# Complete first version of a raw-Bass spectral-mixing layer: truncated forward DFT, block-diagonal complex MLP, inverse DFT through a DRAM spill, and split-precision channel fusion

A Trainium2 kernel in raw Bass, reviewed for correctness before it was run.

## The reference

~~~python
import numpy as np
import jax
import jax.numpy as jnp
def _softmax(x, axis=-1):
    return jax.nn.softmax(x, axis=axis)
def _gelu(x):
    return jax.nn.gelu(x, approximate=True)
def _silu(x):
    return jax.nn.silu(x)
def _sigmoid(x):
    return jax.nn.sigmoid(x)
def _layernorm(x, axis=-1, eps=1e-5):
    m = jnp.mean(x, axis=axis, keepdims=True)
    v = jnp.var(x, axis=axis, keepdims=True)
    return (x - m) / jnp.sqrt(v + eps)
def _scatter_add(tgt, idx, src, axis=0):
    return tgt.at[idx].add(src)
def _segment_sum(src, seg, n):
    return jax.ops.segment_sum(src, seg, n)
kernel_name = 'mk_conv_seq_d1_conv_nchw512_aa349c'
def setup_inputs(seed: int = 0):
    np.random.seed(seed)
    _w = jnp.asarray
    def _rec_inputs():
        import jax
        import jax.numpy as jnp
        _gk = jax.random.key(seed)
        x = -0.000125 + 0.9999 * jax.random.normal(jax.random.fold_in(_gk, 1), (4, 512, 128, 128), jnp.float32)
        return x
    x = _rec_inputs()
    def _L0_conv_setup():
        import jax, jax.numpy as jnp
        import numpy as np
        DIM = 512
        NB = 8
        BS = DIM // NB
        MODES = (64, 33)
        LAM = 0.01
        B, H, W = (4, 128, 128)
        def _complex_linear(zr, zi, wr, wi, br, bi):
            yr = jnp.einsum('bhwni,nij->bhwnj', zr, wr) - jnp.einsum('bhwni,nij->bhwnj', zi, wi) + br
            yi = jnp.einsum('bhwni,nij->bhwnj', zr, wi) + jnp.einsum('bhwni,nij->bhwnj', zi, wr) + bi
            return (yr, yi)
        def _softshrink(y, lam):
            return jnp.sign(y) * jnp.maximum(jnp.abs(y) - lam, 0.0)
        key = jax.random.key(seed)
        ks = jax.random.split(key, 10)
        f32 = jnp.float32
        return {'x': jax.random.normal(ks[0], (B, DIM, H, W), dtype=f32), 'w1_real': jax.random.normal(ks[1], (NB, BS, BS), dtype=f32) * 0.02, 'w1_imag': jax.random.normal(ks[2], (NB, BS, BS), dtype=f32) * 0.02, 'b1_real': jax.random.normal(ks[3], (NB, BS), dtype=f32) * 0.02, 'b1_imag': jax.random.normal(ks[4], (NB, BS), dtype=f32) * 0.02, 'w2_real': jax.random.normal(ks[5], (NB, BS, BS), dtype=f32) * 0.02, 'w2_imag': jax.random.normal(ks[6], (NB, BS, BS), dtype=f32) * 0.02, 'b2_real': jax.random.normal(ks[7], (NB, BS), dtype=f32) * 0.02, 'b2_imag': jax.random.normal(ks[8], (NB, BS), dtype=f32) * 0.02, 'fuse_w': jax.random.normal(ks[9], (DIM, DIM), dtype=f32) * 0.02}
    _L0_conv_all = _L0_conv_setup()
    _L0_conv_in = {k: v for k, v in _L0_conv_all.items() if k in ('w1_real', 'w1_imag', 'b1_real', 'b1_imag', 'w2_real', 'w2_imag', 'b2_real', 'b2_imag', 'fuse_w', )}
    del _L0_conv_all
    return {
        "x": x,
        "L0_conv_w1_real": _L0_conv_in["w1_real"],
        "L0_conv_w1_imag": _L0_conv_in["w1_imag"],
        "L0_conv_b1_real": _L0_conv_in["b1_real"],
        "L0_conv_b1_imag": _L0_conv_in["b1_imag"],
        "L0_conv_w2_real": _L0_conv_in["w2_real"],
        "L0_conv_w2_imag": _L0_conv_in["w2_imag"],
        "L0_conv_b2_real": _L0_conv_in["b2_real"],
        "L0_conv_b2_imag": _L0_conv_in["b2_imag"],
        "L0_conv_fuse_w": _L0_conv_in["fuse_w"],
    }
def reference(x, L0_conv_w1_real, L0_conv_w1_imag, L0_conv_b1_real, L0_conv_b1_imag, L0_conv_w2_real, L0_conv_w2_imag, L0_conv_b2_real, L0_conv_b2_imag, L0_conv_fuse_w):
    import jax
    import jax.numpy as jnp
    def _L0_conv_ref(x, w1_real, w1_imag, b1_real, b1_imag, w2_real, w2_imag, b2_real, b2_imag, fuse_w):
        import jax, jax.numpy as jnp
        import numpy as np
        DIM = 512
        NB = 8
        BS = DIM // NB
        MODES = (64, 33)
        LAM = 0.01
        B, H, W = (4, 128, 128)
        def _complex_linear(zr, zi, wr, wi, br, bi):
            yr = jnp.einsum('bhwni,nij->bhwnj', zr, wr) - jnp.einsum('bhwni,nij->bhwnj', zi, wi) + br
            yi = jnp.einsum('bhwni,nij->bhwnj', zr, wi) + jnp.einsum('bhwni,nij->bhwnj', zi, wr) + bi
            return (yr, yi)
        def _softshrink(y, lam):
            return jnp.sign(y) * jnp.maximum(jnp.abs(y) - lam, 0.0)
        b, c, h, w = x.shape
        Z = jnp.fft.rfft2(x, axes=(-2, -1), norm='ortho')
        Hf, Wf = (Z.shape[-2], Z.shape[-1])
        Zr = jnp.transpose(Z.real.reshape(b, NB, BS, Hf, Wf), (0, 3, 4, 1, 2))
        Zi = jnp.transpose(Z.imag.reshape(b, NB, BS, Hf, Wf), (0, 3, 4, 1, 2))
        hr, hi = _complex_linear(Zr, Zi, w1_real, w1_imag, b1_real, b1_imag)
        hr = jax.nn.gelu(hr, approximate=False)
        hi = jax.nn.gelu(hi, approximate=False)
        yr, yi = _complex_linear(hr, hi, w2_real, w2_imag, b2_real, b2_imag)
        yr = _softshrink(yr, LAM)
        yi = _softshrink(yi, LAM)
        m1, m2 = (min(MODES[0], Hf), min(MODES[1], Wf))
        mask = jnp.zeros((Hf, Wf), dtype=bool).at[:m1, :m2].set(True)[None, :, :, None, None]
        Zr_out = jnp.where(mask, yr, Zr)
        Zi_out = jnp.where(mask, yi, Zi)
        Zr_out = jnp.transpose(Zr_out, (0, 3, 4, 1, 2)).reshape(b, c, Hf, Wf)
        Zi_out = jnp.transpose(Zi_out, (0, 3, 4, 1, 2)).reshape(b, c, Hf, Wf)
        y = jnp.fft.irfft2(Zr_out + 1j * Zi_out, s=(h, w), axes=(-2, -1), norm='ortho')
        y = jnp.einsum('oc,bchw->bohw', fuse_w, y)
        return x + y
    def _gn(v, G=32, eps=1e-5):
        B_, C_, H_, W_ = v.shape
        g = v.reshape(B_, G, C_ // G, H_, W_)
        m = jnp.mean(g, axis=(2, 3, 4), keepdims=True)
        s = jnp.var(g, axis=(2, 3, 4), keepdims=True)
        return ((g - m) / jnp.sqrt(s + eps)).reshape(v.shape)
    def _ln_c(v, eps=1e-6):
        m = jnp.mean(v, axis=1, keepdims=True)
        s = jnp.var(v, axis=1, keepdims=True)
        return (v - m) / jnp.sqrt(s + eps)
    def _ln_t(v, eps=1e-5):
        m = jnp.mean(v, axis=-1, keepdims=True)
        s = jnp.var(v, axis=-1, keepdims=True)
        return (v - m) / jnp.sqrt(s + eps)
    def _to_tokens(v):
        B_, C_, H_, W_ = v.shape
        return v.reshape(B_, C_, H_ * W_).transpose(0, 2, 1)
    def _from_tokens(t, like):
        B_, C_, H_, W_ = like.shape
        return t.transpose(0, 2, 1).reshape(B_, C_, H_, W_)
    x = _L0_conv_ref(x, L0_conv_w1_real, L0_conv_w1_imag, L0_conv_b1_real, L0_conv_b1_imag, L0_conv_w2_real, L0_conv_w2_imag, L0_conv_b2_real, L0_conv_b2_imag, L0_conv_fuse_w)
    return x
_drawn_inputs = setup_inputs
def setup_inputs(seed=0):
    import zlib
    import numpy as np
    out = dict(_drawn_inputs(seed))
    spreads = {}
    factors = {'L0_conv_w1_real': 8.0,
     'L0_conv_w1_imag': 8.0,
     'L0_conv_b1_real': 8.0,
     'L0_conv_b1_imag': 8.0,
     'L0_conv_w2_real': 8.0,
     'L0_conv_w2_imag': 8.0,
     'L0_conv_b2_real': 8.0,
     'L0_conv_b2_imag': 8.0}
    for name, (base, spread) in spreads.items():
        noise = np.random.default_rng([zlib.crc32(name.encode()), seed]).standard_normal(out[name].shape)
        drawn = base * np.exp(spread * noise) if base else spread * noise
        out[name] = jnp.asarray(drawn.astype(out[name].dtype))
    for name, factor in factors.items():
        out[name] = (out[name] * factor).astype(out[name].dtype)
    return out
~~~

## The kernel

A first version; none has passed the check yet.

The kernel rewrites the reference as out = x + fuse(x + irfft2(d)), where d = MLP(Z) − Z on the 64×33 retained modes, so the untouched modes are never transformed. For each image, four 128-channel blocks run 56 PE jobs each through a four-deep ring of PSUM bank pairs. The half-inverted modes are spilled to DRAM, and a tiled second phase finishes the inverse along W and applies the fusion matrix. Fusion uses float32r operands split into high and low parts; all five engines run their own loops, ordered by monotonic semaphores.

~~~python
import concourse.bass as bass
from concourse import mybir
from contextlib import ExitStack
B, C, H, W = 4, 512, 128, 128
NB, BS = 8, 64
KH, KW = 64, 33
LAM = 0.01
P = 128
CB = C // P
R2 = 2 * KW
XC = 8
XB = 4
S1_JOBS = P // 8
S2_JOBS = KH // 8
HC = 8
L_JOBS = KH // HC
T_JOBS = (KW + 7) // 8
I1_KW = 3
I1_JOBS = KW // I1_KW
ECH = 3
TH = 4
TP = TH * W
TILES = H // TH
UN = 4
def job_order():
    jobs = [("s1", j) for j in range(S1_JOBS)] + [("s2", j) for j in range(S2_JOBS)]
    jobs.append(("l1", 0))
    for j in range(1, L_JOBS):
        jobs += [("l1", j), ("l2", j - 1)]
    jobs.append(("l2", L_JOBS - 1))
    jobs += [("t", j) for j in range(T_JOBS)] + [("i1", j) for j in range(I1_JOBS)]
    return jobs
JOBS = job_order()
NJ = len(JOBS)
AT = {job: k for k, job in enumerate(JOBS)}
assert NJ % 4 == 0
def spectral_mix(nc, x, w1r, w1i, w2r, w2i, bias, fuse_t, const, out, spill):
    fp32 = mybir.dt.float32
    fp32r = mybir.dt.float32r
    ALU = mybir.AluOpType
    ACT = mybir.ActivationFunctionType
    x_rows = x.rearrange("b (k c) h w -> (b k) h c w", c=P)
    x_pix = x.rearrange("b (k c) h w -> b c k (h w)", c=P)
    out_pix = out.rearrange("b (k c) h w -> b c k (h w)", c=P)
    spill_r = spill.rearrange("b h m c -> b m h c")
    with ExitStack() as ctx:
        def sb(name, shape, dt=fp32):
            return ctx.enter_context(nc.sbuf_tensor(name, shape, dt))
        def sem(name):
            return ctx.enter_context(nc.semaphore(name))
        cst = sb("cst", [P, 772])
        f_h, f_wr, f_wi = cst[:, 0:128], cst[:, 128:194], cst[:, 194:260]
        g_hr, g_hi, g_w, ident = cst[:, 260:388], cst[:, 388:516], cst[0:R2, 516:644], cst[:, 644:772]
        fuse_hi = sb("fuse_hi", [P, CB, C], fp32r)
        fuse_lo = sb("fuse_lo", [P, CB, C], fp32r)
        mlp_w = sb("mlp_w", [P, 6, P])
        mlp_b = sb("mlp_b", [P, 4])
        xin = sb("xin", [P, XB, XC, W])
        zero = sb("zero", [P, P])
        spill_mark = sb("spill_mark", [P, 1])
        big = sb("big", [P, P * P])
        A = big[:, :].rearrange("p (c k) -> p c k", c=P)
        xt = big[:, 0:4 * CB * TP].rearrange("p (n k q) -> p n k q", n=4, k=CB)
        et = big[0:R2, 4 * CB * TP:6 * CB * TP].rearrange("p (n h c) -> p n h c", n=2, h=TH)
        ot = big[:, 6 * CB * TP:8 * CB * TP].rearrange("p (n k q) -> p n k q", n=2, k=CB)
        modes = sb("modes", [P, 2, KH, KW])
        u = modes[:, :, :, :].rearrange("p r a b -> p (r a b)")[:, 0:2 * CB * TP].rearrange("p (n q) -> p n q", q=TP)
        modes_v = modes[:, :, :, :].rearrange("p r h m -> p r (h m)")
        modes_k = modes[:, :, :, :].rearrange("p r h m -> p (r h) m")
        fuse_raw = big[:, 0:CB * C].rearrange("p (k o) -> p k o", k=CB)
        hid = sb("hid", [P, 2, 2, HC * KW])
        yt = sb("yt", [P, 2, 2, HC * KW])
        clip = sb("clip", [P, 2, HC * KW])
        ymz = sb("ymz", [P, 2, 2, HC * KW])
        V = sb("V", [P, KW, P])
        E = sb("E", [P, ECH, 2, I1_KW * P])
        u_hi = sb("u_hi", [P, 2, CB, TP], fp32r)
        u_lo = sb("u_lo", [P, 2, CB, TP], fp32r)
        ps = ctx.enter_context(nc.psum_tensor("ps", [P, 8, 512], fp32))
        def bank(k, half):
            return ps[:, 2 * (k % 4) + half, :]
        cst_in, fuse_in = sem("cst_in"), sem("fuse_in")
        fuse_hi_ready, fuse_lo_ready = sem("fuse_hi_ready"), sem("fuse_lo_ready")
        zeroed = sem("zeroed")
        w_in, b_in, wneg_ready = sem("w_in"), sem("b_in"), sem("wneg_ready")
        xin_in = [sem(f"xin_in{n}") for n in range(XB)]
        job_done = sem("job_done")
        evac = {n: sem(n) for n in ("a_act", "a_dve", "z_act", "z_dve", "h_act", "y_act",
                                    "v_act", "v_dve", "e_act", "e_dve")}
        PER = {"a_act": S1_JOBS, "a_dve": S1_JOBS, "z_act": S2_JOBS, "z_dve": S2_JOBS, "h_act": L_JOBS,
               "y_act": L_JOBS, "v_act": T_JOBS, "v_dve": T_JOBS - 1, "e_act": I1_JOBS, "e_dve": I1_JOBS}
        clip_ready, ymz_ready, d_ready = sem("clip_ready"), sem("ymz_ready"), sem("d_ready")
        spilled = [sem(f"spilled{n}") for n in range(ECH)]
        image_spilled = sem("image_spilled")
        xt_in = [sem(f"xt_in{n}") for n in range(4)]
        et_in = [sem(f"et_in{n}") for n in range(2)]
        i2_done, mix_done = sem("i2_done"), sem("mix_done")
        u_ready, uhi_ready, ulo_ready, out_ready = sem("u_ready"), sem("uhi_ready"), sem("ulo_ready"), sem("out_ready")
        stored = [sem(f"stored{n}") for n in range(2)]
        block = ctx.enter_context(nc.Block())
        def chunks_of(n):
            return len(range(n, I1_JOBS, ECH))
        def tile_bodies(eng, b, body):
            body(0, True, False)
            with eng.Fori(1, TILES // UN - 1) as q:
                body(q, False, False)
            body(TILES // UN - 1, False, True)
        @block.sync
        def _(sp):
            sp.dma_start(cst[:, :], const).then_inc(cst_in, 16)
            sp.dma_start(fuse_raw, fuse_t.rearrange("(k c) o -> c k o", c=P)).then_inc(fuse_in, 16)
            def load_chunk(g, j):
                sp.dma_start(xin[:, j % XB, :, :], x_rows[g, :, j * XC:(j + 1) * XC, :]).then_inc(xin_in[j % XB], 16)
            def load_rows(g, last):
                for j in range(XB, S1_JOBS if last else S1_JOBS + XB):
                    sp.wait_ge(job_done, g * NJ + (j - XB + 1))
                    load_chunk(g + j // S1_JOBS, j % S1_JOBS)
            with sp.Fori(0, B) as b:
                for j in range(XB):
                    load_chunk(b * CB, j)
                with sp.Fori(0, CB - 1) as cb:
                    load_rows(b * CB + cb, False)
                load_rows(b * CB + (CB - 1), True)
                sp.wait_ge(image_spilled, b + 1)
                def load_tiles(q, first, last):
                    for n in range(UN):
                        m = (b * TILES) + (q * UN + n)
                        if not first:
                            sp.wait_ge(out_ready, m * CB - (UN - 1) * CB)
                        sp.dma_start(xt[:, n, :, :], x_pix[b, :, :, bass.ds(q * (UN * TP) + n * TP, TP)]).then_inc(xt_in[n], 16)
                        if not first or n >= 2:
                            sp.wait_ge(i2_done, m * CB - CB)
                        sp.dma_start(et[:, n % 2, :, :], spill_r[b, :, bass.ds(q * (UN * TH) + n * TH, TH), :]).then_inc(et_in[n % 2], 16)
                tile_bodies(sp, b, load_tiles)
        @block.tensor
        def _(pe):
            mm = nc.tensor.matmul
            def slot_free(g, k):
                if k < 4:
                    return
                stage, j = JOBS[k - 4]
                if stage == "s1":
                    pe.wait_ge(evac["a_act"], g * S1_JOBS + (j + 1))
                    pe.wait_ge(evac["a_dve"], g * S1_JOBS + (j + 1))
                elif stage == "s2":
                    pe.wait_ge(evac["z_act"], g * S2_JOBS + (j + 1))
                    pe.wait_ge(evac["z_dve"], g * S2_JOBS + (j + 1))
                elif stage == "l1":
                    pe.wait_ge(evac["h_act"], g * L_JOBS + (j + 1))
                elif stage == "l2":
                    pe.wait_ge(evac["y_act"], g * L_JOBS + (j + 1))
                elif stage == "t":
                    pe.wait_ge(evac["v_act"], g * T_JOBS + (j + 1))
                    pe.wait_ge(evac["v_dve"], g * (T_JOBS - 1) + min(j + 1, T_JOBS - 1))
                else:
                    pe.wait_ge(evac["e_act"], g * I1_JOBS + (j + 1))
                    pe.wait_ge(evac["e_dve"], g * I1_JOBS + (j + 1))
            pe.wait_ge(cst_in, 16)
            with pe.Fori(0, B) as b:
                with pe.Fori(0, CB) as cb:
                    g = b * CB + cb
                    for k, (stage, j) in enumerate(JOBS):
                        slot_free(g, k)
                        if stage == "s1":
                            pe.wait_ge(xin_in[j % XB], g * (S1_JOBS // XB * 16) + (j // XB + 1) * 16)
                            for i in range(8):
                                last = mm(bank(k, i // 4)[:, (i % 4) * P:(i % 4 + 1) * P],
                                          xin[:, j % XB, i, :], f_h, start=True, stop=True)
                        elif stage == "s2":
                            if j == 0:
                                pe.wait_ge(evac["a_act"], g * S1_JOBS + S1_JOBS)
                                pe.wait_ge(evac["a_dve"], g * S1_JOBS + S1_JOBS)
                            for i in range(8):
                                kh = 8 * j + i
                                o = bank(k, i // 4)[:, (i % 4) * R2:(i % 4 + 1) * R2]
                                mm(o, A[:, :, kh], f_wr, start=True, stop=False)
                                last = mm(o, A[:, :, KH + kh], f_wi, start=False, stop=True)
                        elif stage == "l1":
                            if j == 0:
                                pe.wait_ge(wneg_ready, g * 2 + 2)
                            pe.wait_ge(evac["z_act"], g * S2_JOBS + (j + 1))
                            pe.wait_ge(evac["z_dve"], g * S2_JOBS + (j + 1))
                            for ri, (wa, wb) in enumerate(((0, 2), (1, 0))):
                                o = bank(k, ri)[:, 0:HC * KW]
                                mm(o, mlp_w[:, wa, :], modes_v[:, 0, bass.ts(j, HC * KW)], start=True, stop=False)
                                last = mm(o, mlp_w[:, wb, :], modes_v[:, 1, bass.ts(j, HC * KW)], start=False, stop=True)
                        elif stage == "l2":
                            pe.wait_ge(evac["h_act"], g * L_JOBS + (j + 1))
                            for ri, (wa, wb) in enumerate(((3, 5), (4, 3))):
                                o = bank(k, ri)[:, 0:HC * KW]
                                mm(o, mlp_w[:, wa, :], hid[:, j % 2, 0, :], start=True, stop=False)
                                last = mm(o, mlp_w[:, wb, :], hid[:, j % 2, 1, :], start=False, stop=True)
                        elif stage == "t":
                            if j == 0:
                                pe.wait_ge(d_ready, g * L_JOBS + L_JOBS)
                            for i in range(min(8, KW - 8 * j)):
                                last = nc.tensor.transpose(bank(k, i // 4)[:, (i % 4) * P:(i % 4 + 1) * P],
                                                           modes_k[:, :, 8 * j + i], ident)
                        else:
                            tj = (I1_KW * (j + 1) - 1) // 8
                            pe.wait_ge(evac["v_act"], g * T_JOBS + (tj + 1))
                            pe.wait_ge(evac["v_dve"], g * (T_JOBS - 1) + min(tj + 1, T_JOBS - 1))
                            v = V[:, I1_KW * j:I1_KW * (j + 1), :]
                            mm(bank(k, 0)[:, 0:I1_KW * P], g_hr, v, start=True, stop=True)
                            last = mm(bank(k, 1)[:, 0:I1_KW * P], g_hi, v, start=True, stop=True)
                        last.then_inc(job_done, 1)
                    pe.wait_ge(evac["e_act"], g * I1_JOBS + I1_JOBS)
                    pe.wait_ge(evac["e_dve"], g * I1_JOBS + I1_JOBS)
                def inverse_w(m, n, first):
                    pe.wait_ge(et_in[n % 2], e_count(m, n))
                    for k in range(CB):
                        if not first:
                            pe.wait_ge(u_ready, m * CB - (CB - 1 - k))
                        for h in range(TH):
                            last = mm(ps[:, k, h * W:(h + 1) * W], et[:, n % 2, h, k * P:(k + 1) * P], g_w,
                                      start=True, stop=True)
                        last.then_inc(i2_done, 1)
                def e_count(m, n):
                    return m * 8 + (16 if n % 2 == 0 else 8)
                pe.wait_ge(fuse_hi_ready, 1)
                pe.wait_ge(fuse_lo_ready, 1)
                inverse_w(b * TILES, 0, True)
                def mix_tiles(q, first, last_body):
                    for n in range(UN):
                        m = (b * TILES) + (q * UN + n)
                        if not (last_body and n == UN - 1):
                            inverse_w(m + 1, n + 1, False)
                        for o in range(CB):
                            if not (first and n == 0):
                                pe.wait_ge(out_ready, m * CB - (CB - 1 - o))
                            for k in range(CB):
                                if o == 0:
                                    pe.wait_ge(uhi_ready, m * CB + (k + 1))
                                    pe.wait_ge(ulo_ready, m * CB + (k + 1))
                                w_hi, w_lo = fuse_hi[:, k, o * P:(o + 1) * P], fuse_lo[:, k, o * P:(o + 1) * P]
                                mm(ps[:, CB + o, :], w_hi, u_hi[:, n % 2, k, :], start=(k == 0), stop=False)
                                mm(ps[:, CB + o, :], w_hi, u_lo[:, n % 2, k, :], start=False, stop=False)
                                last = mm(ps[:, CB + o, :], w_lo, u_hi[:, n % 2, k, :], start=False, stop=(k == CB - 1))
                            last.then_inc(mix_done, 1)
                tile_bodies(pe, b, mix_tiles)
                pe.wait_ge(out_ready, (b + 1) * (TILES * CB))
        @block.scalar
        def _(act):
            act.wait_ge(fuse_in, 16)
            nc.scalar.activation(fuse_hi[:, :, :], fuse_raw, ACT.Copy).then_inc(fuse_hi_ready, 1)
            act.wait_ge(fuse_lo_ready, 1)
            with act.Fori(0, B) as b:
                with act.Fori(0, CB) as cb:
                    g = b * CB + cb
                    for k, (stage, j) in enumerate(JOBS):
                        act.wait_ge(job_done, g * NJ + (k + 1))
                        if stage == "s1":
                            nc.scalar.activation(A[:, 8 * j:8 * j + 4, :], bank(k, 0), ACT.Copy).then_inc(evac["a_act"], 1)
                        elif stage == "s2":
                            nc.scalar.activation(modes[:, :, 8 * j:8 * j + 4, :],
                                                 bank(k, 0)[:, 0:4 * R2].rearrange("p (h r m) -> p r h m", h=4, r=2),
                                                 ACT.Copy).then_inc(evac["z_act"], 1)
                        elif stage == "l1":
                            nc.scalar.activation(hid[:, j % 2, 0, :], bank(k, 0)[:, 0:HC * KW], ACT.Gelu, bias=mlp_b[:, 0:1])
                            nc.scalar.activation(hid[:, j % 2, 1, :], bank(k, 1)[:, 0:HC * KW], ACT.Gelu, bias=mlp_b[:, 1:2])\
                                .then_inc(evac["h_act"], 1)
                        elif stage == "l2":
                            if j >= 2:
                                act.wait_ge(clip_ready, g * L_JOBS + (j - 1))
                                act.wait_ge(ymz_ready, g * L_JOBS + (j - 1))
                            nc.scalar.activation(yt[:, j % 2, 0, :], bank(k, 0)[:, 0:HC * KW], ACT.Identity, bias=mlp_b[:, 2:3])
                            nc.scalar.activation(yt[:, j % 2, 1, :], bank(k, 1)[:, 0:HC * KW], ACT.Identity, bias=mlp_b[:, 3:4])\
                                .then_inc(evac["y_act"], 1)
                        elif stage == "t":
                            n = min(4, KW - 8 * j)
                            nc.scalar.activation(V[:, 8 * j:8 * j + n, :], bank(k, 0)[:, 0:n * P], ACT.Copy).then_inc(evac["v_act"], 1)
                        else:
                            if j >= ECH:
                                act.wait_ge(spilled[j % ECH], g * (chunks_of(j % ECH) * 32) + (j // ECH) * 32)
                            nc.scalar.activation(E[:, j % ECH, 0, :], bank(k, 0)[:, 0:I1_KW * P], ACT.Copy).then_inc(evac["e_act"], 1)
                    for n in range(ECH):
                        act.wait_ge(spilled[n], (g + 1) * (chunks_of(n) * 32))
                def upper_parts(m, n, reused):
                    for k in range(CB):
                        act.wait_ge(u_ready, m * CB + (k + 1))
                        if reused:
                            act.wait_ge(mix_done, m * CB - CB)
                        nc.scalar.activation(u_hi[:, n % 2, k, :], u[:, (n % 2) * CB + k, :], ACT.Copy).then_inc(uhi_ready, 1)
                upper_parts(b * TILES, 0, False)
                def tiles(q, first, last_body):
                    for n in range(UN):
                        m = (b * TILES) + (q * UN + n)
                        if not (last_body and n == UN - 1):
                            upper_parts(m + 1, n + 1, not (first and n == 0))
                tile_bodies(act, b, tiles)
                act.wait_ge(stored[0], (b + 1) * (TILES // 2 * 16))
                act.wait_ge(stored[1], (b + 1) * (TILES // 2 * 16))
                act.wait_ge(out_ready, (b + 1) * (TILES * CB))
        @block.vector
        def _(dve):
            dve.wait_ge(fuse_hi_ready, 1)
            nc.vector.tensor_tensor(fuse_lo[:, :, :], fuse_raw, fuse_hi[:, :, :].bitcast(fp32), ALU.subtract).then_inc(fuse_lo_ready, 1)
            dve.wait_ge(fuse_lo_ready, 1)
            with dve.Fori(0, B) as b:
                with dve.Fori(0, CB) as cb:
                    g = b * CB + cb
                    for k, (stage, j) in enumerate(JOBS):
                        if stage == "l1" or (stage, j) == ("t", T_JOBS - 1):
                            continue
                        if stage == "l2":
                            dve.wait_ge(evac["y_act"], g * L_JOBS + (j + 1))
                            if j:
                                dve.wait_ge(d_ready, g * L_JOBS + j)
                            nc.vector.tensor_scalar(clip[:, :, :], yt[:, j % 2, :, :], -LAM, LAM, ALU.max, ALU.min).then_inc(clip_ready, 1)
                            dve.wait_ge(clip_ready, g * L_JOBS + (j + 1))
                            dve.wait_ge(ymz_ready, g * L_JOBS + (j + 1))
                            nc.vector.tensor_tensor(modes_v[:, :, bass.ts(j, HC * KW)], ymz[:, j % 2, :, :], clip[:, :, :],
                                                    ALU.subtract).then_inc(d_ready, 1)
                            continue
                        dve.wait_ge(job_done, g * NJ + (k + 1))
                        if stage == "s1":
                            nc.vector.tensor_copy(A[:, 8 * j + 4:8 * j + 8, :], bank(k, 1)).then_inc(evac["a_dve"], 1)
                        elif stage == "s2":
                            nc.vector.tensor_copy(modes[:, :, 8 * j + 4:8 * j + 8, :],
                                                  bank(k, 1)[:, 0:4 * R2].rearrange("p (h r m) -> p r h m", h=4, r=2))\
                                .then_inc(evac["z_dve"], 1)
                        elif stage == "t":
                            nc.vector.tensor_copy(V[:, 8 * j + 4:8 * j + 8, :], bank(k, 1)).then_inc(evac["v_dve"], 1)
                        else:
                            if j >= ECH:
                                dve.wait_ge(spilled[j % ECH], g * (chunks_of(j % ECH) * 32) + (j // ECH) * 32)
                            nc.vector.tensor_copy(E[:, j % ECH, 1, :], bank(k, 1)[:, 0:I1_KW * P]).then_inc(evac["e_dve"], 1)
                    for n in range(ECH):
                        dve.wait_ge(spilled[n], (g + 1) * (chunks_of(n) * 32))
                def form_u(m, q16, n, reused):
                    dve.wait_ge(xt_in[n % UN], b * (TILES // UN * 16) + q16)
                    for k in range(CB):
                        dve.wait_ge(i2_done, m * CB + (k + 1))
                        if reused:
                            dve.wait_ge(uhi_ready, m * CB - (2 * CB - 1 - k))
                            dve.wait_ge(ulo_ready, m * CB - (2 * CB - 1 - k))
                        nc.vector.tensor_tensor(u[:, (n % 2) * CB + k, :], ps[:, k, :], xt[:, n % UN, k, :], ALU.add).then_inc(u_ready, 1)
                    for k in range(CB):
                        dve.wait_ge(uhi_ready, m * CB + (k + 1))
                        if reused:
                            dve.wait_ge(mix_done, m * CB - CB)
                        nc.vector.tensor_tensor(u_lo[:, n % 2, k, :], u[:, (n % 2) * CB + k, :], u_hi[:, n % 2, k, :].bitcast(fp32),
                                                ALU.subtract).then_inc(ulo_ready, 1)
                form_u(b * TILES, 16, 0, False)
                def tiles(q, first, last_body):
                    for n in range(UN):
                        m = (b * TILES) + (q * UN + n)
                        if not (last_body and n == UN - 1):
                            form_u(m + 1, q * 16 + (16 if n < UN - 1 else 32), n + 1, not (first and n == 0))
                        if not first or n >= 2:
                            dve.wait_ge(stored[n % 2], m * 8 - (0 if n % 2 == 0 else 8))
                        for o in range(CB):
                            dve.wait_ge(mix_done, m * CB + (o + 1))
                            nc.vector.tensor_tensor(ot[:, n % 2, o, :], ps[:, CB + o, :], xt[:, n, o, :], ALU.add).then_inc(out_ready, 1)
                tile_bodies(dve, b, tiles)
                dve.wait_ge(stored[0], (b + 1) * (TILES // 2 * 16))
                dve.wait_ge(stored[1], (b + 1) * (TILES // 2 * 16))
        @block.gpsimd
        def _(pool):
            nc.gpsimd.memset(zero[:, :], 0.0).then_inc(zeroed, 1)
            nc.gpsimd.memset(mlp_w[:, :, :], 0.0).then_inc(zeroed, 1)
            pool.wait_ge(zeroed, 2)
            with pool.Fori(0, B) as b:
                with pool.Fori(0, CB) as cb:
                    g = b * CB + cb
                    for n, w in ((0, w1r), (1, w1i), (3, w2r), (4, w2i)):
                        wk = w.rearrange("(k i) a j -> k i a j", i=2)
                        for i in range(2):
                            pool.dma_start(mlp_w[i * BS:(i + 1) * BS, n, i * BS:(i + 1) * BS], wk[cb, i, :, :]).then_inc(w_in, 16)
                    pool.dma_start(mlp_b[:, :], bias[cb, :, :]).then_inc(w_in, 16)
                    pool.wait_ge(w_in, g * 144 + 144)
                    for n in (1, 4):
                        nc.gpsimd.tensor_tensor(mlp_w[:, n + 1, :], zero[:, :], mlp_w[:, n, :], ALU.subtract).then_inc(wneg_ready, 1)
                    for j in range(L_JOBS):
                        pool.wait_ge(evac["y_act"], g * L_JOBS + (j + 1))
                        if j >= 2:
                            pool.wait_ge(d_ready, g * L_JOBS + (j - 1))
                        nc.gpsimd.tensor_tensor(ymz[:, j % 2, :, :], yt[:, j % 2, :, :], modes_v[:, :, bass.ts(j, HC * KW)],
                                                ALU.subtract).then_inc(ymz_ready, 1)
                    for j in range(I1_JOBS):
                        pool.wait_ge(evac["e_act"], g * I1_JOBS + (j + 1))
                        pool.wait_ge(evac["e_dve"], g * I1_JOBS + (j + 1))
                        for ri in range(2):
                            pool.dma_start(spill[b, :, ri * KW + I1_KW * j:ri * KW + I1_KW * (j + 1), bass.ds(cb * P, P)],
                                           E[:, j % ECH, ri, :].rearrange("p (m c) -> p m c", c=P)).then_inc(spilled[j % ECH], 16)
                    pool.wait_ge(job_done, g * NJ + NJ)
                def tiles(q, first, last_body):
                    for n in range(UN):
                        m = (b * TILES) + (q * UN + n)
                        pool.wait_ge(out_ready, m * CB + CB)
                        pool.dma_start(out_pix[b, :, :, bass.ds(q * (UN * TP) + n * TP, TP)], ot[:, n % 2, :, :]).then_inc(stored[n % 2], 16)
                for n in range(ECH):
                    pool.wait_ge(spilled[n], (b + 1) * (CB * chunks_of(n) * 32))
                nc.gpsimd.tensor_tensor(spill_mark[:, :], zero[:, 0:1], zero[:, 0:1], ALU.add).then_inc(image_spilled, 1)
                tile_bodies(pool, b, tiles)
            for n in range(2):
                pool.wait_ge(stored[n], B * TILES // 2 * 16)
def transform_constants():
    import numpy as np
    t = 2 * np.pi * np.outer(np.arange(H), np.arange(KH)) / H
    f = 2 * np.pi * np.outer(np.arange(W), np.arange(KW)) / W
    ck = np.where(np.arange(KW) == 0, 1.0, 2.0)[None, :]
    c = np.zeros((P, 772))
    c[:, 0:128] = np.concatenate([np.cos(t), -np.sin(t)], 1)
    c[:, 128:194] = np.concatenate([np.cos(f), -np.sin(f)], 1) / W
    c[:, 194:260] = np.concatenate([np.sin(f), np.cos(f)], 1) / W
    c[:, 260:388] = np.concatenate([np.cos(t).T, -np.sin(t).T], 0)
    c[:, 388:516] = np.concatenate([np.sin(t).T, np.cos(t).T], 0)
    c[0:R2, 516:644] = np.concatenate([(ck * np.cos(f)).T, -(ck * np.sin(f)).T], 0) / H
    c[:, 644:772] = np.eye(P)
    return c.astype(np.float32)
def kernel(x, L0_conv_w1_real, L0_conv_w1_imag, L0_conv_b1_real, L0_conv_b1_imag,
           L0_conv_w2_real, L0_conv_w2_imag, L0_conv_b2_real, L0_conv_b2_imag, L0_conv_fuse_w):
    import numpy as np
    import concourse.bacc as bacc
    from concourse.bass_utils import run_bass_kernel_spmd
    bias = np.stack([np.asarray(v).reshape(CB, P) for v in (L0_conv_b1_real, L0_conv_b1_imag, L0_conv_b2_real, L0_conv_b2_imag)], -1)
    arrays = {"x": x, "w1r": L0_conv_w1_real, "w1i": L0_conv_w1_imag, "w2r": L0_conv_w2_real, "w2i": L0_conv_w2_imag,
              "bias": bias, "fuse_t": np.asarray(L0_conv_fuse_w).T, "const": transform_constants()}
    arrays = {n: np.ascontiguousarray(a) for n, a in arrays.items()}
    nc = bacc.Bacc("TRN2", target_bir_lowering=False, num_devices=1)
    aps = [nc.dram_tensor(n, a.shape, mybir.dt.float32, kind="ExternalInput").ap() for n, a in arrays.items()]
    out = nc.dram_tensor("out", (B, C, H, W), mybir.dt.float32, kind="ExternalOutput").ap()
    spill = nc.dram_tensor("spill", (B, H, R2, C), mybir.dt.float32, kind="Internal").ap()
    spectral_mix(nc, *aps, out, spill)
    r = run_bass_kernel_spmd(nc, [arrays], core_ids=[0])
    return r.results[0]["out"]
~~~

## The check

The check is the build for the chip, then a run in the instruction-level simulator with its race detector on. The run must end, and the outputs must be finite and agree with the reference within bounds. The ways it can end:

A. it passes
B. a data race: two accesses to the same memory (SBUF, PSUM or DRAM) that nothing orders, a PSUM bank conflict among them
C. a semaphore race: a wait that different increments can meet, or an increment or clear that is not ordered with a wait and can change what the wait sees
D. deadlock or hang: instructions wait on each other for ever, whether the build finds the cycle, the simulator stops, or the run times out
E. NaN or inf turns up in an output or on the way
F. wrong values: finite, but they differ from the reference by more than the check allows
G. a read of memory that was never written or still holds another tile's data, or an access out of bounds
H. the build refuses the kernel: no space, an operand or instruction that the hardware rules do not allow, or a check of the builder such as low-precision accumulation
I. the chip stops the program with an error

## The review, before the run

**PSUM ring.** Job k uses banks 2(k%4) and 2(k%4)+1. `slot_free` looks at `JOBS[k - 4]` and waits for that job's evacuations. ACT alone drains l1 and l2, so `h_act` or `y_act` suffices. The last t job has one column, no DVE copy, and `min(j + 1, T_JOBS - 1)` accounts for it. NJ = 16+8+16+5+11 = 56, so the ring closes. The first four jobs of the next block are covered by the full `e_act`/`e_dve` waits, or by `out_ready` after an image. ACT and DVE drain different banks. In s2 each start/stop pair closes before the next start in its bank, which respects the PSUM page's zero-region rule.

**Aliases in `big`.** `A` shares storage with `fuse_raw`, `xt`, `et` and `ot`. Both ACT and DVE pass `fuse_lo_ready` before writing A. SP loads tiles only after `image_spilled`, which follows every PE read of A. Before the next image's A writes, ACT waits for `stored` = (b+1)·256 and `out_ready` = (b+1)·128. DVE waits for `stored`, whose DMAs followed `out_ready`. Safe.

**`u` over `modes`.** It needs 4096 of 4224 elements. The first write follows `i2_done`, hence all transposes. Reuse waits `m * CB - (2 * CB - 1 - k)` = 4(m−2)+k+1 for both readers. Correct.

**MLP stage.** `clip` is overwritten after d(j−1), and `ymz[j%2]` after d(j−2). `yt[j%2]` waits for clip and ymz of j−2. `hid` reuse is ordered because l1(j) follows l2(j−2) in `JOBS`. d(j) waits for `ymz_ready`, so Pool has read Z first. DVE waits on `clip_ready` before its own read of `clip`; this is the same-engine hazard the Trainium skill's "VectorE: DVE Perf Modes" describes.

**Weights.** Nine DMAs give 144 per block, and the wait asks for the full total. Pool reloads only after `job_done` = (g+1)·56. By then PE has waited for `d_ready`, so ACT's bias reads are finished.

**DMA counts.** `xin` gains 64 per slot per block, matching `g * (S1_JOBS // XB * 16)`; the reload of chunk j waits for job j−4. `spilled` adds 32 per chunk over 4, 4 and 3 chunks; the waits match. For `et`, an even tile needs 8m+16 and an odd tile 8m+8; `e_count` gives those. `xt` reuse waits 4(m−3), which means tile m−4 is out. `stored` waits 8m or 8m−8. No slot semaphore has two generations in flight.

**Deadlock.** PE runs inverse(m+1) and then mix(m). DVE runs form_u(m+1) and then out(m). form_u(m+1) needs mix(m−1) and inverse(m+1), both earlier in PE order. mix(m) needs out(m−1) and the parts of u(m), both earlier on DVE. There is no cycle.

**Coverage and bounds.** V columns 0–32, all 66 spill rows and all of `modes` are written before use. `mlp_w` is cleared first. The largest g in a prefetch is 15.

**Mathematics.** `f_wr` and `f_wi` give the correct complex forward product. The two 1/128 factors implement the ortho norm. `ck` is 1 at kw=0 and 2 elsewhere, and the Nyquist column is not retained. Shrinkage as y − clip(y) is exact. Subtracting Z and adding x is linear and sound. The hi·hi + hi·lo + lo·hi split keeps fusion close to fp32.

**Space.** About 195.6 kB per partition, and exactly eight PSUM banks.

**Least trust.** The builder's rules deserve it. Several copies pair differently shaped operands of equal size, such as `A[:, 8 * j:8 * j + 4, :]` (4×128) with `bank(k, 0)` (512). The i1 matmul pairs V's 3×128 view with 384 output columns. Many waits also use register expressions. A strict shape check, or register exhaustion, would refuse the build. Next come interleaved strided accesses in `modes`: they are disjoint, but only if the race detector compares them exactly.

Chances: A 63%, B 8%, C 3%, D 4%, E 2%, F 6%, G 2%, H 11%, I 1%.

Forecast: A

## The result

The version passed the check.

## Why

The version passed the build, the simulator and its race detector. No other try or ablation is shown, so the slips below come from reading the code and are not run.

**PSUM ring.** A block has 56 jobs, and job k reuses the bank pair of job k−4. `slot_free` waits for whichever engines drain `JOBS[k - 4]`. The last "t" job, index 44, has one column and no DVE copy, so a block gives `v_dve` only four increments. `min(j + 1, T_JOBS - 1)` allows for that. Without it, PE at index 48 would stand before job 48's matmuls waiting for a fifth increment. DVE, having skipped job 44 and copied jobs 45 to 47, would wait for `job_done` of job 48. That is a deadlock.

**Storage shared in `big`.** `A`, `xt`, `et` and `ot` overlap. The first tile loads of an image have no wait but `sp.wait_ge(image_spilled, b + 1)`. Pool raises it only after 512, 512 and 384 increments per image on the three spill semaphores. It therefore covers both the PE reads of `A` and the DRAM writes that the `et` loads read back. In the other direction, SP prefetches the next image without waiting for stores, and PE waits only for `out_ready`. The ACT and DVE waits on `stored`, 256 per image and slot, are what keep `A` channels 96 to 127 off `ot` while it is being stored.

**Second-phase buffers.**
- PSUM banks 0 to 3: every tile m but an image's first waits for `u_ready` at 4(m−1)+k+1.
- PSUM banks 4 to 7: every tile m but an image's first waits for `out_ready` at 4(m−1)+o+1.
- `u_hi` and `u_lo`: reuse waits for `mix_done` at 4m−4, which means tile m−2 is mixed.
- `et`: loads after an image's first two wait for `i2_done` at the same value, so tile m−2 has been read.
- `e_count` asks 8m+16 for even m and 8m+8 for odd m, exactly the loads issued so far. If odd tiles also asked 8m+16, PE would stand before inverse m waiting for the load of tile m+2. SP would hold that load until inverse m was done.

**Same-engine reads.** DVE waits on `clip_ready` before reading its own `clip`. Its `u_lo` subtraction waits on `uhi_ready`, which follows ACT's read of `u`, so the earlier write of `u` has completed. The Trainium skill's page "VectorE: DVE Perf Modes" says the pipeline flush alone does not make such a read safe.

**MLP stage.** `modes` holds Z until d overwrites it. The write of d(j) follows `ymz_ready`, so Pool has read Z. It also follows `y_act`, so the first-layer matmuls have read it.

**Numerics.** out = x + fuse(x + irfft2(d)) follows from linearity, with d zero outside the 64×33 modes. `ck` doubles every retained column except kw = 0, and the Nyquist column is not retained. y − clip(y) is the softshrink. Fusion adds both cross terms of the high/low split.

**Not settled.** The pass gives no error size, so it does not show whether the low parts are needed or how wide the margin is. It does show that the builder accepted the operand views of different shape and the register expressions in waits. Which of the waits are redundant is not shown.

## On a chip

A simulator pass does not settle the accuracy of the chip's table-based `Gelu` or of its float32r products. The skill page "ScalarE: Activation LUTs" says activation tables are fitted to a per-function error budget; for float32r accuracy nothing is shown. Run time on the chip is not shown either.

## The review in hindsight

The forecast was right. The deciding step was counting semaphores per trip with real numbers: the 56-job ring with the missing fifth `v_dve` increment, the 8m+16 and 8m+8 values of `e_count`, and the `stored` totals that guard the switch from `ot` back to `A`.

There was one real gap. The second phase's PSUM reuse and the `u_hi`/`u_lo` reuse were not worked out. At most they appear as bare dependencies in the deadlock paragraph, such as "form_u(m+1) needs mix(m−1)"; that inverse(m+1) needs u(m) is not named at all. The lines `pe.wait_ge(u_ready, m * CB - (CB - 1 - k))` and `act.wait_ge(mix_done, m * CB - CB)` deserved the same arithmetic as `et` and `xt`. They hold, so the verdict did not suffer.

The least trusted place was the builder's view of differently shaped operands, such as a 4×128 view against 512 columns. The build accepted them; nothing printed before the result settled that point.

## What to carry to other kernels

In a hand-synchronised kernel, write each wait as "the count after trip t" and compare it with the increments issued by then, paying special attention to short last jobs that skip an engine. Where phases share storage, check both directions of the switch, including DMAs still reading the old contents. Give a DVE instruction that reads what an earlier DVE instruction wrote a semaphore path, direct or through another engine, because the DVE pipeline flush is no visibility fence.
